# A change to a kernel

A Trainium2 kernel in raw Bass for eight cores. Each change is traced through the code before it is run; then its result is given, and at the end why.

## The inputs

The reference program's inputs, by name, type and shape, before any split over the cores:

~~~text
L0_attn_x: float32 [8, 256, 128]
L0_attn_Wq: float32 [16, 64, 128]
L0_attn_Wk: float32 [16, 64, 128]
L0_attn_Wv: float32 [16, 64, 128]
L0_attn_Wo: float32 [128, 1024]
L0_attn_bo: float32 [128]
L0_ffn_Wqkv: float32 [6, 128, 3072]
L0_ffn_q_scale: float32 [6, 64]
L0_ffn_k_scale: float32 [6, 64]
L0_ffn_Wo: float32 [6, 1024, 128]
L0_ffn_ln_g: float32 [6, 128]
L0_ffn_ln_b: float32 [6, 128]
L0_ffn_W1: float32 [6, 128, 682]
L0_ffn_b1: float32 [6, 682]
L0_ffn_W2: float32 [6, 341, 128]
L0_ffn_b2: float32 [6, 128]
L0_c: float32 [8, 128]
L0_wmod: float32 [128, 768]
L1_attn_Wq: float32 [128, 1024]
L1_attn_Wk: float32 [128, 1024]
L1_attn_Wv: float32 [128, 1024]
L1_attn_Wo: float32 [1024, 128]
L1_ffn_w_gate: float32 [352, 128]
L1_ffn_w_up: float32 [352, 128]
L1_ffn_w_down: float32 [128, 352]
L1_c: float32 [8, 128]
L1_wmod: float32 [128, 768]
~~~

## The kernel

This version passes the check below. Parts that the changes do not touch are left out, as marked.

~~~python
from contextlib import ExitStack
import numpy as np
import concourse.bass as bass
from concourse import mybir
ALU = mybir.AluOpType
ACT = mybir.ActivationFunctionType
AX = mybir.AxisListType
F32 = mybir.dt.float32
BF16 = mybir.dt.bfloat16
P = 128
NCORES = 8
S = 256
DH = 64
PAIRS = 8
INNER = PAIRS * P
DEPTH = 6
WIN = 32
# ... lines 18 to 22 left out
FIRST = 8
# ... lines 24 to 27 left out
MASKED = -1.0e30
# ... lines 29 to 31 left out
QUADS = PAIRS // 2
ITEMS = DEPTH * 2 * QUADS
QUARTER = DH // 4
ROTARY_ORDER = np.concatenate([np.arange(a, a + QUARTER) for a in (0, DH // 2, QUARTER, 3 * QUARTER)])
PARTNERS = [(i + QUARTER) % WIN for i in range(WIN)]
class Chain:
    def __init__(self, e, sem, base):
        self.e, self.sem, self.base, self.n = e, sem, base, 0
# ... lines 40 to 43 left out
def build(nc, xT, cT, wmod, bo, w0, w1, wl, f1, f2, cols, tabs, mask, mats, wgu, wd, out):
    ctx = ExitStack()
    with ctx:
        def sb(name, shape, dt=F32):
            return ctx.enter_context(nc.sbuf_tensor(name, shape, dt))
        def sem(name):
            return ctx.enter_context(nc.semaphore(name))
# ... lines 51 to 62 left out
        MSK = sb("MSK", [P, 2, P])
        MSKB = sb("MSKB", [P, 2, 2 * P], BF16)
        MAT = sb("MAT", [P, 5, P])
        IDB = sb("IDB", [P, P], BF16)
# ... lines 67 to 77 left out
        lpt = sb("lpt", [P, 2, 4 * DH])
        lk = sb("lk", [P, PAIRS, WIN + S])
# ... lines 80 to 88 left out
        qkT = sb("qkT", [P, PAIRS, 2, S])
        vb = sb("vb", [P, PAIRS, 2, P])
# ... lines 91 to 96 left out
        rs = sb("rs", [P, 2, 16])
# ... lines 98 to 107 left out
        pe_ = share(2048, 2, 1024)
        pn = share(4096, 2, 1024)
# ... lines 110 to 127 left out
        s_mat = [sem("s_mat0"), sem("s_mat1")]
# ... lines 129 to 131 left out
        s_co = sem("s_co")
# ... lines 133 to 143 left out
        s_m = sem("s_m")
        s_qk = sem("s_qk")
        s_sq = sem("s_sq")
        s_ssq = sem("s_ssq")
        s_t1 = sem("s_t1")
        s_ln = sem("s_ln")
        s_rn = sem("s_rn")
        s_pz = sem("s_pz")
        s_kn = sem("s_kn")
        s_vev = sem("s_vev")
        s_sc = sem("s_sc")
        s_mx = sem("s_mx")
        s_nb = sem("s_nb")
        s_exp = sem("s_exp")
        s_rs = sem("s_rs")
        s_pn = sem("s_pn")
        s_pt = sem("s_pt")
        s_av = sem("s_av")
        s_oev = sem("s_oev")
        s_wo = sem("s_wo")
        s_wl = [sem("s_wl0"), sem("s_wl1")]
        s_wf = [sem("s_wf0"), sem("s_wf1")]
        s_lt = sem("s_lt")
        s_sh = sem("s_sh")
        s_t2 = sem("s_t2")
        s_add = sem("s_add")
        s_vp = sem("s_vp")
        f_mid = sem("f_mid")
        f_cen = sem("f_cen")
        f_sq = sem("f_sq")
        f_xg = sem("f_xg")
        f_var = sem("f_var")
        f_ln = sem("f_ln")
        f_rs = sem("f_rs")
        f_n = sem("f_n")
        f_h = sem("f_h")
        f_gate = sem("f_gate")
        f_a = sem("f_a")
        f_out = sem("f_out")
        g_qk = sem("g_qk")
        g_vp = sem("g_vp")
        g_qev = sem("g_qev")
        g_vev = sem("g_vev")
        g_sc = sem("g_sc")
        g_d = sem("g_d")
        g_mx = sem("g_mx")
        g_exp = sem("g_exp")
# ... lines 191 to 196 stand in the diff
        g_pta = sem("g_pta")
        g_ptv = sem("g_ptv")
        g_av = sem("g_av")
        g_oev = sem("g_oev")
        g_wo = sem("g_wo")
        g_res = sem("g_res")
        l_res = sem("l_res")
        n_cen = sem("n_cen")
        n_sq = sem("n_sq")
        n_var = sem("n_var")
        n_ln = sem("n_ln")
        n_rs = sem("n_rs")
        n_xn = sem("n_xn")
        n_h = sem("n_h")
        n_diag = sem("n_diag")
        s_idle = sem("s_idle")
        n_row = sem("n_row")
        f_ge = sem("f_ge")
        f_gu = sem("f_gu")
        f_y = sem("f_y")
        q_abs = sem("q_abs")
        q_sgn = sem("q_sgn")
        q_op = [sem("q_op0"), sem("q_op1")]
        q_sc = sem("q_sc")
        q_sp = sem("q_sp")
        q_q = sem("q_q")
        q_t = sem("q_t")
        q_wt = sem("q_wt")
        q_gu = sem("q_gu")
        q_silu = sem("q_silu")
        q_mul = sem("q_mul")
        q_ev = sem("q_ev")
        q_y = sem("q_y")
        q_res = sem("q_res")
        COUNTERS = [g_av, g_d, g_exp, g_mx, g_oev, g_pn, g_pta, g_ptv, g_qev, g_qk, g_res, g_sc, g_tp,
                    g_vev, g_vp, g_w, g_wo, g_f]
        MEAN, CENTRE, ONES, IDN, HEADS2 = (MAT[:, i, :] for i in range(5))
        B_LN = 1
        B_EARLY = 0, 4
        HALVES = slice(0, HALF), slice(HALF, S)
        def keep_warm(e, bank, times):
            for _ in range(times):
                e.matmul(PS[:, bank, 0:P], idle[:, :], idle[:, :], start=True, stop=True)
# ... lines 240 to 253 left out
        def ln_apply(e, call, k, scale, offset, c=slice(0, S)):
            g, o = MOD[:, k, scale:scale + 1], MOD[:, k, offset:offset + 1]
            e.wait_ge(n_rs, call + 1)
            e.scalar_tensor_tensor(out=xc[:, c], in0=PS[:, B_LN, c], scalar=g, in1=xq[:, c],
                                   op0=ALU.mult, op1=ALU.mult).then_inc(n_xn, 1)
# ... lines 259 to 261 left out
            else:
                for h in range(2):
                    r = slice(h * DH, (h + 1) * DH)
                    i = e.tensor_scalar(XS[r, 0, h:h + S], xc[r, :], o[r, :], None, ALU.add)
                i.then_inc(n_h, 1)
        def rows_dve(e):
            for i, j in enumerate((4, 3)):
                x = e.tensor_scalar(diag[:, i, :], IDN, MOD[:, 1, j:j + 1], float(P), ALU.mult, ALU.mult)
# ... lines 270 to 292 left out
        def tokens_dve(e):
            e.wait_ge(n_rs, 5)
            for j, c in enumerate(HALVES):
                i = e.scalar_tensor_tensor(out=xc[:, c], in0=PS[:, B_LN, c], scalar=dev[:, j:j + 1], in1=rows[:, 0, :],
                                           op0=ALU.mult, op1=ALU.mult)
# ... lines 298 to 301 left out
        def mod_pe(e, k, columns, bank):
# ... lines 303 to 305 left out
            i.then_inc(s_m, 1)
        def mod_dve(e, chain, k, bank, a, b):
            chain(e.tensor_copy(MOD[:, k, a:b], PS[:, bank, a:b]))
            for j in range(a, b):
                g = MOD[:, k, j:j + 1]
                sg, ab = MT[:, 0:1, j // 3], MT[:, 1:2, j // 3]
                if j % 3 == 1:
                    chain(e.tensor_scalar(g, g, 1.0, None, ALU.add))
                if j % 3 == 2:
                    e.tensor_scalar(sg, g, 0.0, 2.0, ALU.is_ge, ALU.mult)
                    chain(e.scalar_tensor_tensor(out=ab, in0=g, scalar=-1.0, in1=g, op0=ALU.mult, op1=ALU.max))
                    e.tensor_scalar(sg, sg, -1.0, None, ALU.add)
                    chain(e.tensor_scalar(ab, ab, 0.25, None, ALU.max))
                    chain(e.tensor_tensor(g, sg, ab, ALU.mult))
        NS, LAST = PAIRS, 12
        HEADS = [(i // 2, slice(i % 2 * DH, (i % 2 + 1) * DH), slice(i * WIN, (i + 1) * WIN)) for i in range(4)]
        BY_VECTOR = 2
# ... lines 323 to 326 left out
        def steps(e, base, stages, beside=None):
            for s in range(NS + LAST):
                for stage, lag in stages:
                    if 0 <= s - lag < NS:
# ... lines 331 to 336 left out
        def rounds(order, after=()):
            for r in range(2 * DEPTH + 4):
                for stage, times, offset in order:
# ... lines 340 to 346 left out
        def local_pe(e):
# ... lines 348 to 365 left out
            def project_v(n):
                l, j, g = place(n)
                if g % 2 == 0:
# ... lines 369 to 376 left out
                    for b in range(4):
                        a = j * HALF + b * WIN
                        for i, (c, r, q) in enumerate(HEADS):
                            m = e.matmul(PS[q, B_V, b * P:(b + 1) * P].rearrange("p (a d) -> p a d", a=2),
                                         XS[:, l % 2, a:a + WIN], wv[:, i, :, :], start=True, stop=True)
                    m.then_inc(s_vp, 1)
            def norms(n):
# ... lines 384 to 389 left out
                for u in range(4):
                    for c, r, q in HEADS:
                        a = c * HALF + u * WIN
                        i = e.matmul(PS[q, B_NORM, 2 * HALF + u:2 * HALF + u + 1], sq[:, p, a:a + WIN],
                                     ONES[:, r.start:r.start + 1], start=True, stop=True)
                i.then_inc(s_ssq, 1)
            def scores(n):
# ... lines 397 to 401 left out
                e.matmul(PS[:, B_SCORE, 0:4 * DH], IDB[:, :], MSKB[:, j, :], start=True, stop=False,
                         skip_group_check=True)
                for u in range(4):
                    for c, r, q in HEADS:
                        a = j * HALF + u * WIN
                        i = e.matmul(PS[q, B_SCORE, u * DH:(u + 1) * DH],
                                     qk[r, p, c * HALF + u * WIN:c * HALF + (u + 1) * WIN],
                                     lk[r, 2 * g + c, a:a + 2 * WIN],
                                     start=False, stop=(u == 3), skip_group_check=True)
                i.then_inc(s_sc, 1)
            def values(n):
# ... lines 413 to 420 left out
                blocks_ = [(j, b, b * DH + WIN, DH if b < 3 else WIN, b * WIN) for b in range(4)]
                if j:
                    blocks_.append((0, 3, 0, WIN, 0))
                for s, (k, b, a, w, o) in enumerate(blocks_):
                    d = b * 4 * DH + g * DH
                    for c, r, q in HEADS:
                        i = e.matmul(PS[r, B_VALUES[c], o:o + w], lv_[q, l % 2, k, d:d + DH], lpt[q, p, a:a + w],
# ... lines 428 to 505 left out
        def local_act(e):
# ... lines 507 to 531 left out
            def exps(n, h):
# ... lines 533 to 538 left out
                for u in (2 * h, 2 * h + 1):
                    x = e.activation(pe_[:, p, u * DH:(u + 1) * DH], PS[:, B_SCORE, u * DH:(u + 1) * DH],
# ... lines 541 to 552 left out
                    e.wait_ge(s_wo, n - 1)
                a, b = B_VALUES
                e.activation(ot[:, p, :].rearrange("p (c n) -> p c n", c=2), PS[:, a:b + 1, 0:HALF],
                             ACT.Copy).then_inc(s_oev, 1)
            def spread(f):
                e.wait_ge(f_cen, f + 1)
                e.activation(c2[:, :], PS[:, B_FFN, 0:HALF], ACT.Square).then_inc(f_sq, 1)
            def deviation(f):
                e.wait_ge(f_var, f + 1)
                e.activation(rstd[:, :], PS[:, B_FFN, 0:HALF], ACT.Ln, bias=KC[:, 2:3]).then_inc(f_ln, 1)
                e.wait_ge(f_ln, f + 1)
                e.activation(rstd[:, :], rstd[:, :], ACT.Exp, scale=-0.5).then_inc(f_rs, 1)
            def gate_table(f):
                e.preload_act_table_set("gelu_and_others")
            def gates(f):
                l = f // 2
                e.wait_ge(f_gate, f + 1)
                if f:
                    e.wait_ge(f_gu, 3 * f)
                for i, (o, w) in enumerate(FCH):
                    b = l * NV + C_B1G + i
                    e.activation(ga[0:w, i, :], PS[0:w, B_FFN, i * HALF:(i + 1) * HALF], ACT.Gelu,
                                 bias=CO[0:w, b:b + 1]).then_inc(f_ge, 1)
                e.preload_act_table_set("natural_log_exp_and_others")
            def half_square(n):
                ln_square(e, 2, HALVES[0])
            def half_deviation(n):
                ln_deviation(e, 2, HALVES[0])
            def evac_early(t):
                e.wait_ge(s_early, t + 1)
                e.activation(qkT[:, t, :, 0:HALF],
                             PS[:, B_EARLY[t % 2], 0:2 * HALF].rearrange("p (i n) -> p i n", i=2), ACT.Copy)
                e.activation(vb[:, t, 0, :], PS[:, B_EARLY[t % 2], 2 * HALF:3 * HALF], ACT.Copy).then_inc(s_eev, 1)
            def magnitudes(n):
                e.wait_ge(s_add, ITEMS)
                quant_act(e, 2 + n)
                quant_sign(e, 2 + n)
            rounds([
                (norms, 4, -1), (exps_high, 4, -2), (evac_v, 4, -1), (evac_early, 8, -2), (evac, 4, -3),
                (squares, 4, 0), (magnitudes, 2, 0), (exps_low, 4, -1), (norms, 4, 0), (half_square, 1, 0),
                (exps_high, 4, -1), (evac_early, 8, -1), (evac_v, 4, 0), (half_deviation, 1, 0), (evac, 4, -2),
                (evac_early, 8, 0), (squares, 4, 1), (exps_low, 4, 0), (norms, 4, 1), (exps_high, 4, 0),
                (evac_v, 4, 1), (evac, 4, -1), (evac_early, 8, 1), (magnitudes, 2, 1), (squares, 4, 2),
                (exps_low, 4, 1), (exps_high, 4, 1), (evac_early, 8, 2), (spread, 1, -1), (norms, 4, 2),
# ... lines 597 to 603 stand in the diff
                if n >= 2:
                    e.wait_ge(s_add, n - 1)
                e.stream_shuffle(rt[:, p, :], PS[:, p, :], PARTNERS).then_inc(s_sh, 1)
            def rotary(n):
                l, j, g = place(n)
                p = n % 2
                e.wait_ge(s_sq, n + 1)
                if n % (2 * QUADS) == 0:
                    e.wait_ge(s_lt, 4 * (l + 1))
                table = LT[:, l % 2, 0:2, j * HALF:(j + 1) * HALF].unsqueeze(2).broadcast_to([P, 2, 2, HALF])
                e.tensor_tensor(t1[:, p, :].rearrange("p (i c n) -> p i c n", i=2, c=2),
                                PS[:, p, :].rearrange("p (i c n) -> p i c n", i=2, c=2), table,
                                ALU.mult).then_inc(s_t1, 1)
            def keys(n):
                l, j, g = place(n)
                p = n % 2
                e.wait_ge(s_rn, n + 1)
                if n >= 4:
                    e.wait_ge(s_exp, n - 3)
                e.tensor_scalar(rq[:, n % 4, :], rn[:, p, 2 * HALF:2 * HALF + 4], 1e12, None, ALU.min)
                e.wait_ge(s_add, n + 1)
                e.scalar_tensor_tensor(out=lk[:, 2 * g:2 * g + 2, WIN + j * HALF:WIN + (j + 1) * HALF],
                                       in0=rn[:, p, 0:2 * HALF].rearrange("p (c n) -> p c n", c=2), scalar=1e12,
                                       in1=qk[:, p, 2 * HALF:4 * HALF].rearrange("p (c n) -> p c n", c=2),
                                       op0=ALU.min, op1=ALU.mult).then_inc(s_kn, 1)
            def maxima(n):
                p = n % 2
                e.wait_ge(s_sc, n + 1)
                top = PS[:, B_SCORE, 4 * DH:4 * DH + 4]
                e.tensor_reduce(top, PS[:, B_SCORE, 0:4 * DH].rearrange("p (u k) -> p u k", u=4),
                                AX.X, ALU.max).then_inc(s_mx, 1)
                e.wait_ge(s_mx, n + 1)
                e.scalar_tensor_tensor(out=nb[:, p, :], in0=top, scalar=-1.0, in1=rq[:, n % 4, :],
                                       op0=ALU.mult, op1=ALU.mult).then_inc(s_nb, 1)
            def sums(n):
                p = n % 2
                e.wait_ge(s_exp, n + 1)
                if n >= 2:
                    e.wait_ge(s_pn, n - 1)
                e.reciprocal(rs[:, p, 0:4], sm[:, p, 0:4]).then_inc(s_rs, 1)
            def turn(n):
                p = n % 2
                e.wait_ge(s_pn, n + 1)
                if n >= 2:
                    e.wait_ge(s_av, n - 1)
                e.transpose(lpt[:, p, :], pn[:, p, 0:4 * DH]).then_inc(s_pt, 1)
            def middle(f):
                l, j = divmod(f, 2)
                e.wait_ge(s_wo, (f + 1) * QUADS)
                if f:
                    e.wait_ge(f_cen, f)
                for h in range(2):
                    r, a = slice(h * DH, (h + 1) * DH), j * HALF + h
                    i = e.tensor_tensor(RM[r, a:a + HALF], PS[r, B_WO, 0:HALF], XS[r, l % 2, a:a + HALF], ALU.add)
                i.then_inc(f_mid, 1)
            def gains(f):
                l = f // 2
                e.wait_ge(f_sq, f + 1)
                e.tensor_scalar(xg[:, :], PS[:, B_FFN, 0:HALF], CO[:, l * NV + C_G:l * NV + C_G + 1], None,
                                ALU.mult).then_inc(f_xg, 1)
            def normed(f):
                l = f // 2
                e.wait_ge(f_rs, f + 1)
                e.tensor_tensor(xg[:, :], xg[:, :], rstd[:, :], ALU.mult).then_inc(f_n, 1)
                e.wait_ge(f_n, f + 1)
                e.tensor_scalar(hl[:, :], xg[:, :], CO[:, l * NV + C_B:l * NV + C_B + 1], None,
                                ALU.add).then_inc(f_h, 1)
            def gated(f):
                l = f // 2
                e.wait_ge(f_a, f + 1)
                for i, (o, w) in enumerate(FCH):
                    b = l * NV + C_B1A + i
                    e.wait_ge(f_ge, 3 * f + i + 1)
                    if f:
                        e.wait_ge(f_y, f)
                    e.scalar_tensor_tensor(out=hg[0:w, i, :], in0=PS[0:w, B_V, i * HALF:(i + 1) * HALF],
                                           scalar=CO[0:w, b:b + 1], in1=ga[0:w, i, :],
                                           op0=ALU.add, op1=ALU.mult).then_inc(f_gu, 1)
            def finish(f):
                l, j = divmod(f, 2)
                e.wait_ge(f_y, f + 1)
                for h in range(2):
                    r, a = slice(h * DH, (h + 1) * DH), j * HALF + h
                    out = XS[r, (l + 1) % 2, a:a + HALF] if l + 1 < DEPTH else R[r, j * HALF:(j + 1) * HALF]
                    i = e.scalar_tensor_tensor(out=out, in0=PS[r, B_FFN, 0:HALF],
                                               scalar=CO[r, l * NV + C_B2:l * NV + C_B2 + 1],
                                               in1=RM[r, a:a + HALF], op0=ALU.add, op1=ALU.add)
                i.then_inc(f_out, 1)
            def join(n):
                e.wait_ge(f_out, 2 * DEPTH - 1 + n)
                c = HALVES[n]
                e.scalar_tensor_tensor(out=X[:, c], in0=R[:, c], scalar=MOD[:, 0, 5:6], in1=X[:, c],
# ... lines 696 to 701 stand in the diff
                    e.wait_ge(s_sc, ITEMS)
                for o in range(4 * n, 4 * n + 4):
                    quant(e, 2 + o // OPS, o % OPS)
            rounds([
# ... lines 706 to 712 stand in the diff
                (gated, 1, -1), (turn, 4, 1), (finish, 1, -1), (join, 2, 1), (keys, 4, 3)],
                (quantize, join, half_apply))
        def rotary_table(e, l, i):
            if l >= 2:
                e.wait_ge(s_t1, (l - 1) * 2 * QUADS)
            c = l * NV + (C_QS, C_KS, C_QSR, C_KSR)[i]
            e.tensor_scalar(LT[:, l % 2, i, :], TAB[:, i, :], CO[:, c:c + 1], None, ALU.mult).then_inc(s_lt, 1)
        def local_pool(e):
            def table(n):
                if n >= 4:
                    rotary_table(e, n // 4, n % 4)
            def rotated(n):
                l, j, g = place(n)
                p = n % 2
                if n % (2 * QUADS) == 0:
                    e.wait_ge(s_lt, 4 * (l + 1))
                e.wait_ge(s_sh, n + 1)
                table = LT[:, l % 2, 2:4, j * HALF:(j + 1) * HALF].unsqueeze(2).broadcast_to([P, 2, 2, HALF])
                x = rt[:, p, :].rearrange("p (i c n) -> p i c n", i=2, c=2)
                e.tensor_tensor(x, x, table, ALU.mult).then_inc(s_t2, 1)
            def add(n):
                p = n % 2
                e.wait_ge(s_t1, n + 1)
                e.wait_ge(s_t2, n + 1)
                if n >= 2:
                    e.wait_ge(s_sc, n - 1)
                e.tensor_tensor(qk[:, p, :], t1[:, p, :], rt[:, p, :], ALU.add).then_inc(s_add, 1)
            def divide(n):
                p = n % 2
                e.wait_ge(s_rs, n + 1)
                if n >= 2:
                    e.wait_ge(s_pt, n - 1)
                e.tensor_tensor(pn[:, p, 0:256].rearrange("p (g k) -> p g k", g=4),
                                pe_[:, p, 0:256].rearrange("p (g k) -> p g k", g=4),
                                rs[:, p, 0:4].unsqueeze(2).broadcast_to([P, 4, DH]), ALU.mult).then_inc(s_pn, 1)
            def signs(n):
                quant_pool(e, 2 + n)
            rounds([
                (rotated, 4, 0), (add, 4, 0), (table, 2, 4), (divide, 4, -1), (rotated, 4, 1), (add, 4, 1),
                (table, 2, 5), (signs, 2, 0), (divide, 4, 0), (rotated, 4, 2), (signs, 2, 1), (add, 4, 2),
                (divide, 4, 1), (rotated, 4, 3), (add, 4, 3), (divide, 4, 2)],
                (signs,))
        def score_bank(k, n, j):
# ... lines 756 to 758 left out
        def block_pe(e, k):
            new = slice(k * HALF, S)
            def project(t, n):
                if t == 0:
                    e.wait_ge(n_h, 3 * k + 1)
                    if k:
                        e.wait_ge(s_eev, PAIRS)
# ... lines 766 to 787 left out
            def scores(t, n):
# ... lines 789 to 793 left out
                for j in range(2):
                    for h in range(2):
                        r = slice(h * DH, (h + 1) * DH)
# ... lines 797 to 800 left out
            def turn(t, n):
                p = t % 2
                e.wait_ge(g_pn, FIRST + n + 1)
                e.wait_ge(g_pta, FIRST + n)
                e.wait_ge(g_ptv, FIRST + n)
                for h in range(2):
                    for kt in range(2):
                        for j in range(2):
                            o = kt * S + j * P
                            c = (2 * h + j) * S + kt * P
                            i = e.transpose(PS[:, 4 + h, o:o + P], pn[:, p, c:c + P], IDN)
                i.then_inc(g_tp, 1)
            def values(t, n):
# ... lines 814 to 817 left out
                for h in range(2):
                    for kt in range(2):
                        i = e.matmul(PS[h * DH:(h + 1) * DH, 6, 0:S],
                                     vb[:, t, kt, h * DH:(h + 1) * DH], pt[:, p, h, kt, :],
                                     start=(kt == 0), stop=(kt == 1), skip_group_check=True)
                i.then_inc(g_av, 1)
            def project_out(t, n):
# ... lines 825 to 828 left out
                i = e.matmul(PS[:, 7, 0:S], WB[:, 3 * INNER + t * P:3 * INNER + (t + 1) * P],
                             ot[:, p, :], start=(t == 0), stop=(t == NS - 1))
# ... lines 831 to 834 left out
            order = ([(scores, 1), (project, 0), (project_v, 0), (project_out, 6), (values, 4), (turn, 3)],
                     [(scores, 1), (project_v, 0), (project, 0), (project_out, 7), (values, 5), (turn, 4)])[k]
            steps(e, k * NS, order, fill)
        def block_act(e, k):
            new = slice(k * HALF, S)
            def evac_qk(t, n):
                e.wait_ge(g_qk, FIRST + n + 1)
                if k:
                    e.wait_ge(g_vp, FIRST + n + 1)
                    e.wait_ge(g_sc, FIRST + 2 * (n - PAIRS + 1))
# ... lines 845 to 852 left out
                e.wait_ge(g_exp, FIRST + n - 1)
                e.activation(s1[:, t % 2, 0:2 * S], PS[:, 2, :], ACT.Copy).then_inc(g_cp, 1)
            def evac_v(t, n):
                e.wait_ge(g_vp, FIRST + n + 1)
                e.wait_ge(g_av, FIRST + n - 7)
                if k:
                    e.wait_ge(g_qk, FIRST + n + 1)
                e.activation(vb[:, t, k:, :], new_values(k).rearrange("p (j d) -> p j d", d=P),
                             ACT.Copy).then_inc(g_vev, 1)
            def exps(t, n):
                p = t % 2
                e.wait_ge(g_d if k else g_mx, FIRST + (2 * n + 2 if k else n + 1))
                e.wait_ge(g_pn, FIRST + n - 1)
                e.wait_ge(g_w, FIRST + n - 1)
                if k == 0:
                    for g in range(4):
                        i = e.activation(pe_[:, p, g * S:(g + 1) * S], s1[:, p, g * S:(g + 1) * S],
                                         ACT.Exp, bias=nb[:, p, g:g + 1], scale=-SC0 * FILL,
                                         accum_out=sm[:, p, g:g + 1])
                    i.then_inc(g_exp, 1)
                else:
                    a, d = (v[:, p, :].rearrange("p (g k) -> p g k", k=4)[:, :, 1:4] for v in (al, dl))
                    e.wait_ge(g_dl, n - PAIRS + 1)
                    e.activation(a, d, ACT.Exp, scale=DH ** -0.5)
                    e.activation(pe_[:, p, :], s1[:, p, :], ACT.Exp,
                                 scale=DH ** -0.5).then_inc(g_exp, 1)
            def evac_pt(t, n):
                p = t % 2
                e.wait_ge(g_tp, FIRST + n + 1)
                e.wait_ge(g_av, FIRST + n - 1)
                e.activation(pt[:, p, 0, :, :].rearrange("p a n -> p (a n)"), PS[:, 4, :],
                             ACT.Copy).then_inc(g_pta, 1)
                if k and t < PAIRS - BY_VECTOR:
                    e.activation(pt[:, p, 1, :, :].rearrange("p a n -> p (a n)"), PS[:, 5, :],
                                 ACT.Copy).then_inc(g_ptv, 1)
            def evac_o(t, n):
                p = t % 2
                e.wait_ge(g_av, FIRST + n + 1)
                e.wait_ge(g_wo, FIRST + n - 1)
                e.activation(ot[:, p, :], PS[:, 6, 0:S], ACT.Copy).then_inc(g_oev, 1)
            def magnitudes(s):
                if s in WEIGHTS_ABS:
                    quant_act(e, WEIGHTS_ABS.index(s))
                    quant_sign(e, WEIGHTS_ABS.index(s))
# ... lines 897 to 902 stand in the diff
            def soft(t, n):
                p = t % 2
                chain = Chain(e, s_cs, before * SOFT[0] + (n - before) * SOFT[k])
                e.wait_ge(g_exp, FIRST + n - 1)
                if k == 0:
                    s1v = s1[:, p, :].rearrange("p (j n) -> p j n", j=2)
                    e.wait_ge(g_sc, FIRST + 2 * n + 2)
                    chain(e.tensor_scalar(s1v[:, 1, :], PS[:, 3, :], 0.0, None, ALU.is_equal))
                    e.wait_ge(g_cp, n + 1)
                    e.scalar_tensor_tensor(out=s1v[:, 0, :], in0=PS[:, 2, :], scalar=0.0, in1=s1v[:, 0, :],
                                           op0=ALU.is_equal, op1=ALU.subtract).then_inc(g_d, 1)
                    e.tensor_tensor(s1v[:, 1, :], s1v[:, 1, :], PS[:, 3, :], ALU.subtract).then_inc(g_d, 1)
                    e.wait_ge(g_d, FIRST + 2 * n + 2)
                    chain(e.tensor_reduce(mx[:, p, 0:4], s1[:, p, :].rearrange("p (g q) -> p g q", g=4),
                                          AX.X, ALU.min))
                    e.tensor_scalar(nb[:, p, :], mx[:, p, 0:4], SC0 * FILL, None, ALU.mult).then_inc(g_mx, 1)
                else:
                    for j in range(2):
                        e.wait_ge(g_sc, FIRST + 2 * n + j + 1)
                        i = e.tensor_reduce(bm[:, p, 8 * j:8 * j + 8],
                                            PS[:, score_bank(k, n, j), :].rearrange("p (g q) -> p g q", g=8),
                                            AX.X, ALU.max)
                    chain(i)
                    e.tensor_tensor_scan(mx[:, p, :], LIM[:, :], bm[:, p, :], 0.0, ALU.min, ALU.max).then_inc(g_mx, 1)
                    e.wait_ge(g_mx, FIRST + n + 1)
                    for j in range(2):
                        e.tensor_tensor(
                            s1[:, p, j * 512:(j + 1) * 512].rearrange("p (g q) -> p g q", g=8),
                            PS[:, score_bank(k, n, j), :].rearrange("p (g q) -> p g q", g=8),
                            mx[:, p, 8 * j:8 * j + 8].rearrange("p (g o) -> p g o", o=1)
                            .broadcast_to([P, 8, 64]), ALU.subtract).then_inc(g_d, 1)
                assert chain.n == SOFT[k]
            def weights(t, n):
                p = t % 2
                e.wait_ge(g_exp, FIRST + n + 1)
                e.wait_ge(g_pn, FIRST + n - 1)
                if k == 0:
                    e.reciprocal(rs[:, p, 0:4], sm[:, p, 0:4]).then_inc(g_w, 1)
                    return
                chain = Chain(e, s_cw, (n - before) * WGHT[k])
                chain(e.tensor_reduce(sm[:, p, :], pe_[:, p, :].rearrange("p (g q) -> p g q", g=16),
                                      AX.X, ALU.add))
                chain(e.tensor_tensor_scan(ls[:, p, :], al[:, p, :], sm[:, p, :], 0.0, ALU.mult, ALU.add))
                e.reciprocal(wt[:, p, :], ls[:, p, :]).then_inc(g_w, 1)
                assert chain.n == WGHT[k], chain.n
            def evac_pt(t, n):
                p = t % 2
                if k and t < PAIRS - BY_VECTOR:
                    return
                e.wait_ge(g_tp, FIRST + n + 1)
                e.wait_ge(g_av, FIRST + n - 1)
# ... lines 954 to 960 stand in the diff
                    e.tensor_tensor(pn[:, p, :].rearrange("p (g q) -> p g q", g=16),
                                    pe_[:, p, :].rearrange("p (g q) -> p g q", g=16),
                                    wt[:, p, :].unsqueeze(2).broadcast_to([P, 16, 64]), ALU.mult).then_inc(g_pn, 1)
            def residual(t, n):
                if t == NS - 1:
                    e.wait_ge(g_wo, FIRST + n + 1)
# ... lines 967 to 982 stand in the diff
                    v = [a[:, p, :].rearrange("p (g q) -> p g q", g=4) for a in (pn, pe_)]
                    f = rs[:, p, 0:4].rearrange("p (g o) -> p g o", o=1).broadcast_to([P, 4, S])
                else:
                    chain = Chain(e, s_cp, (n - before) * 3)
                    w, a, u = (v[:, p, :].rearrange("p (g k) -> p g k", k=4) for v in (wt, al, rs))
                    chain(e.tensor_tensor(u[:, :, 0:3], w[:, :, 0:3], a[:, :, 1:4], ALU.mult))
                    for i in (2, 1, 0):
                        j = e.tensor_tensor(w[:, :, i:i + 1], u[:, :, i:i + 1], w[:, :, i + 1:i + 2], ALU.mult)
                        if i:
                            chain(j)
                    j.then_inc(g_f, 1)
                    e.wait_ge(g_f, FIRST + n - before + 1)
                    v = [a[:, p, :].rearrange("p (g q) -> p g q", g=16) for a in (pn, pe_)]
                    f = wt[:, p, :].rearrange("p (g o) -> p g o", o=1).broadcast_to([P, 16, 64])
                if k and t >= PAIRS - BY_VECTOR:
                    return
                e.tensor_tensor(v[0], v[1], f, ALU.mult).then_inc(g_pn, 1)
            def steps_down(t, n):
                p = t % 2
                e.wait_ge(g_mx, FIRST + n + 1)
                m = mx[:, p, :].rearrange("p (g k) -> p g k", k=4)
                e.tensor_tensor(dl[:, p, :].rearrange("p (g k) -> p g k", k=4)[:, :, 1:4],
                                m[:, :, 0:3], m[:, :, 1:4], ALU.subtract).then_inc(g_dl, 1)
            def signs(s):
                if s in WEIGHTS_SIGN:
                    quant_pool(e, WEIGHTS_SIGN.index(s))
            order = ([(divide, 0)],
                     [(steps_down, 1), (divide, 2)])[k]
            steps(e, k * NS, order, signs if k == 0 else None)
        TOKENS, HIDDEN = 4, 6
        def job(n):
            if n < 3:
                return WG[:, n, :, :].rearrange("p k n -> p (k n)")
            return (WD, tok[:, 0:P], tok[:, P:S], hid[:, 0, :], hid[:, 1, :])[n - 3][:, :]
        def width(n):
            return QI if n == 3 or n >= HIDDEN else P if n >= TOKENS else S
        def blocks(x, n):
            return x[:, n % 2, 0:width(n)].rearrange("p (b q) -> p b q", q=BLOCK)
        def quant_act(e, n):
            x = job(n)
            if n < TOKENS:
                e.wait_ge(s_wq, 16 * 4)
            if n >= 2:
# ... lines 1026 to 1029 left out
        def quant_pool(e, n):
# ... lines 1031 to 1033 left out
            half = blk[:, n % 2, 2, 0:width(n) // BLOCK].unsqueeze(2).broadcast_to([P, width(n) // BLOCK, BLOCK])
            e.tensor_tensor(x, x, half, ALU.mult).then_inc(q_sp, 1)
        def quant(e, n, k):
# ... lines 1037 to 1043 left out
            if k == 1:
                e.wait_ge(done, before + 1)
                e.tensor_scalar(scale, scale, 1.0 / 6.0, 1e-12, ALU.mult, ALU.max).then_inc(done, 1)
            if k == 2:
                e.wait_ge(done, before + 2)
                e.tensor_scalar(half, scale, 0.5, None, ALU.mult).then_inc(q_sc, 1)
            if k == 3:
                e.reciprocal(inverse, scale).then_inc(done, 1)
            if k == 4:
                e.wait_ge(done, before + 3)
                e.tensor_tensor(blocks(mag, n), blocks(mag, n),
                                inverse.unsqueeze(2).broadcast_to([P, w // BLOCK, BLOCK]), ALU.mult).then_inc(done, 1)
# ... lines 1056 to 1058 left out
            if k == 6:
                e.tensor_scalar(t, a, 5.0, 2.0, ALU.is_gt, ALU.mult).then_inc(done, 1)
# ... lines 1061 to 1064 left out
            if k == 12:
                e.wait_ge(done, before + 11)
                e.scalar_tensor_tensor(out=c, in0=t, scalar=2.0, in1=c, op0=ALU.mult, op1=ALU.add).then_inc(done, 1)
            if k == 13:
                e.wait_ge(done, before + 12)
                e.wait_ge(q_sp, n + 1)
                e.tensor_tensor(job(n), c, sgn[:, p, 0:w], ALU.mult).then_inc(q_q, 1)
        def fp4_pe(e):
            e.wait_ge(q_q, TOKENS)
            for k in range(2):
                for i, (o, w) in enumerate(QCH):
                    x = e.transpose(PS[:, 4 + k, o:o + w], WG[0:w, i, k, :], IDN[0:w, 0:w])
            x.then_inc(q_t, 1)
            for i, (o, w) in enumerate(QCH):
                x = e.transpose(PS[0:w, 6, i * P:(i + 1) * P], WD[:, o:o + w], IDN)
            x.then_inc(q_t, 1)
            keep_warm(e, 0, 85)
            for j, c in enumerate(HALVES):
                e.wait_ge(q_q, TOKENS + j + 1)
                e.transpose(PS[:, 7, c], tok[:, c], IDN).then_inc(q_t, 1)
# ... lines 1085 to 1093 left out
            for j in range(2):
# ... lines 1095 to 1097 left out
                for i, (o, w) in enumerate(QCH):
                    x = e.transpose(PS[0:w, j, i * P:(i + 1) * P], hid[:, j, o:o + w], IDN)
# ... lines 1100 to 1136 left out
        def fp4_dve(e):
            def multiply(j):
                e.wait_ge(q_gu, 2 * j + 2)
                e.wait_ge(q_silu, j + 1)
                e.tensor_tensor(hid[:, j, :], PS[:, 4 + j, 0:QI], act_[:, j, :], ALU.mult).then_inc(q_mul, 1)
# ... lines 1142 to 1153 left out
            for j, c in enumerate(HALVES):
                e.wait_ge(q_y, j + 1)
                e.scalar_tensor_tensor(out=X[:, c], in0=PS[:, 6 + j, 0:P], scalar=MOD[:, 1, 5:6], in1=X[:, c],
                                       op0=ALU.mult, op1=ALU.add).then_inc(q_res, 1)
        block = ctx.enter_context(nc.Block())
        @block.sync
        def _(e):
            e.dma_start(X[:, :], xT).then_inc(s_x, 16)
            e.dma_start(MAT[:, 0:2, :], mats[:, 0:2, :]).then_inc(s_mat[0], 16)
# ... lines 1163 to 1178 left out
            e.dma_start(MAT[:, 2:5, :], mats[:, 2:5, :]).then_inc(s_mat[1], 16)
# ... lines 1180 to 1184 left out
            e.dma_start(CO[:, :], cols).then_inc(s_co, 16)
            e.dma_start(TAB[:, :, :], tabs).then_inc(s_co, 16)
            e.dma_start(MSK[:, :], mask).then_inc(s_co, 16)
# ... lines 1188 to 1191 left out
            e.wait_ge(g_wo, FIRST + NS)
# ... lines 1193 to 1204 left out
        def _(e):
            e.wait_ge(s_idle, 1)
            keep_warm(e, 0, 25)
            e.wait_ge(s_mat[0], 16)
# ... lines 1209 to 1212 left out
            e.wait_ge(s_m, 1)
            mod_pe(e, 0, (0, 1), 2)
            mod_pe(e, 0, (2, 3, 4, 5), 7)
            e.wait_ge(s_mat[1], 16)
# ... lines 1217 to 1244 left out
            ln_deviation(e, 1)
            local_act(e)
            ln_square(e, 3, HALVES[1])
            ln_deviation(e, 3, HALVES[1])
            rows_act(e)
            block_act(e, 1)
            tokens_act(e)
            fp4_act(e)
        @block.gpsimd
        def _(e):
            chain = Chain(e, s_pz, 0)
            chain(e.memset(lk[:, :, 0:WIN], 0.0))
            chain(e.memset(XS[DH:P, :, 0:1], 0.0))
            chain(e.memset(RM[DH:P, 0:1], 0.0))
            chain(e.memset(al[:, :, :], 0.0))
            chain(e.memset(LIM[:, :], BIG))
            chain(e.memset(LIM[:, 0:16:4], -BIG))
            chain(e.memset(WG[QCH[2][1]:P, 2, :, :], 0.0))
            assert chain.n == ZEROED
            e.wait_ge(s_co, 16 * 3)
            for i in range(4):
                rotary_table(e, 0, i)
            block_pool(e, 0)
            local_pool(e)
            block_pool(e, 1)
            fp4_pool(e)
        @block.vector
        def _(e):
            e.memset(idle[:, :], 0.0).then_inc(s_idle, 1)
            for i, v in enumerate((NFLOOR, NBIAS, LN_EPS)):
                x = e.memset(KC[:, i:i + 1], v)
            x.then_inc(s_kc, 1)
            chain = Chain(e, s_v, 0)
            e.wait_ge(s_c, 1)
            chain(e.tensor_scalar(CE[:, :], CE[:, :], 1.0, None, ALU.add))
            chain(e.reciprocal(CR[:, :], CE[:, :]))
            e.tensor_tensor(CE[:, :], CT[:, :], CR[:, :], ALU.mult).then_inc(s_m, 1)
            e.wait_ge(s_m, 2)
            mod_dve(e, chain, 0, 2, 0, 2)
            ln_apply(e, 0, 0, 1, 0)
            e.wait_ge(s_m, 3)
            mod_dve(e, chain, 0, 7, 2, 6)
            e.wait_ge(s_bo, 16)
            chain(e.tensor_tensor(BO[:, :], BO[:, :], MOD[:, 0, 2:3], ALU.mult))
# ... lines 1289 to 1302 stand in the diff
            tokens_dve(e)
            fp4_dve(e)
def _tables():
    half = np.arange(0, DH, 2, dtype=np.float32)
    inv = (np.float32(1.0) / np.float32(10000.0) ** (half / np.float32(DH))).astype(np.float32)
    tok = np.arange(S, dtype=np.float32)
    freq = np.concatenate([tok[:, None] * inv[None, :]] * 2, -1)
    base = ((half + np.float32(0.4 * DH)) / np.float32(1.4 * DH)).astype(np.float32)
    scale = (base[None, :] ** ((tok - S // 2) / (WIN // 2))[:, None]).astype(np.float32)
    scale = np.concatenate([scale, scale], -1)
    cos, sin = np.cos(freq), np.sin(freq)
    sign = np.where(np.arange(DH) < DH // 2, -1.0, 1.0).astype(np.float32)
    qk = np.float32(8.0)
    tabs = [cos * scale * qk, cos / scale, sin * scale * sign * qk, sin / scale * sign]
    return np.stack([np.tile(t.T[ROTARY_ORDER], (2, 1)) for t in tabs], 1).astype(np.float32)
def _mask():
    i, j = np.arange(WIN)[:, None], np.arange(2 * WIN)[None, :]
    band = np.where((j < i) | (j > i + WIN), MASKED, 0.0)
    m = np.zeros((4, WIN, 2, 2, 2 * WIN), np.float32)
    m[:] = band[None, :, None, None, :]
    m[0, :, 0, :, :WIN] = MASKED
    return m.reshape(P, 2, P)
def _mats():
    ones = np.kron(np.eye(2), np.ones((DH, DH)))
    mean = np.full((P, P), 1.0 / P)
    heads = np.tile(ones[:, ::DH], (1, DH))
    return np.stack([mean, np.eye(P) - mean, ones, np.eye(P), heads], 1).astype(np.float32)
def kernel(**inputs):
    import concourse.bacc as _bacc
    from concourse.bass_utils import run_bass_kernel_spmd as _run
    a = {k: np.asarray(v) for k, v in inputs.items()}
    def chunks(w):
        return w.reshape(-1, P, w.shape[-1]).transpose(1, 0, 2).reshape(P, -1)
    w0 = np.concatenate([a["L0_attn_W" + n].reshape(INNER, P).T for n in "qkv"]
                        + [chunks(a["L0_attn_Wo"].T)], 1)
    w1 = np.concatenate([a["L1_attn_W" + n] for n in "qkv"] + [chunks(a["L1_attn_Wo"])], 1)
    qk = a["L0_ffn_Wqkv"][:, :, :2 * INNER].reshape(DEPTH, P, 2 * INNER // DH, DH)[..., ROTARY_ORDER]
    wl = np.concatenate([qk.reshape(DEPTH, P, 2 * INNER), a["L0_ffn_Wqkv"][:, :, 2 * INNER:],
                         np.stack([chunks(w) for w in a["L0_ffn_Wo"]])], 2)
    cols = np.zeros((P, DEPTH, NV), np.float32)
    cols[:, :, C_G], cols[:, :, C_B], cols[:, :, C_B2] = (a["L0_ffn_" + n].T for n in ("ln_g", "ln_b", "b2"))
    for i, (o, w) in enumerate(FCH):
        cols[:w, :, C_B1A + i] = a["L0_ffn_b1"][:, o:o + w].T
        cols[:w, :, C_B1G + i] = a["L0_ffn_b1"][:, FI + o:FI + o + w].T
    for c, n in ((C_QS, "q_scale"), (C_KS, "k_scale")):
        v = a["L0_ffn_" + n].T
        cols[:, :, c] = np.concatenate([v[ROTARY_ORDER]] * 2)
        partner = np.concatenate([v[DH // 2:], v[:DH // 2]])
# ... lines 1351 to 1369 left out
~~~

## The check

Each version is built for the chip and then run in the instruction-level simulator with its race detector on. The run must end, and the outputs must be finite and agree with the reference within bounds. A version can fail by a data race, a semaphore race, a deadlock, NaN or inf, wrong values, a read of memory that it has not written, or a refusal by the build. The simulator fills memory that was never written with NaN and refuses most reads of bytes that still belong to an earlier tile.

## Change 1, to the kernel above

~~~diff
--- before.py
+++ after.py
@@ -191,6 +191,7 @@
         g_w = sem("g_w")
         g_f = sem("g_f")
         g_dl = sem("g_dl")
+        s_band = sem("s_band")
         g_cp = sem("g_cp")
         g_pn = sem("g_pn")
         g_tp = sem("g_tp")
@@ -597,7 +598,7 @@
                 (evac_early, 8, 3), (evac_v, 4, 2), (deviation, 1, -1), (gate_table, 1, -1), (squares, 4, 3),
                 (evac, 4, 0), (evac_early, 8, 4), (gates, 1, -1), (exps_low, 4, 2), (evac_early, 8, 5)],
                 (evac_early, magnitudes, half_square, half_deviation))
-        def local_dve(e):
+        def local_dve(e, chain):
             def partners(n):
                 p = n % 2
                 e.wait_ge(s_qk, n + 1)
@@ -696,6 +697,10 @@
                                        op0=ALU.mult, op1=ALU.add).then_inc(l_res, 1)
             def half_apply(n):
                 ln_apply(e, 2, 1, 1, 0, HALVES[0])
+            def second_mod(n):
+                if n == 0:
+                    e.wait_ge(s_m, 4)
+                    mod_dve(e, chain, 1, 7, 0, 6)
             def quantize(n):
                 if n == 0:
                     e.wait_ge(s_ssq, ITEMS)
@@ -706,7 +711,7 @@
                 (partners, 4, 0), (quantize, 7, -1), (sums, 4, -2), (join, 2, 0), (maxima, 4, -1), (rotary, 4, 0),
                 (quantize, 7, 0), (turn, 4, -2), (keys, 4, 0), (sums, 4, -1),
                 (partners, 4, 1), (half_apply, 1, 0), (maxima, 4, 0), (rotary, 4, 1), (turn, 4, -1),
-                (keys, 4, 1), (sums, 4, 0), (partners, 4, 2), (maxima, 4, 1),
+                (keys, 4, 1), (second_mod, 1, 0), (sums, 4, 0), (partners, 4, 2), (maxima, 4, 1),
                 (quantize, 7, 1), (quantize, 7, 2), (middle, 1, -1), (rotary, 4, 2), (turn, 4, 0),
                 (quantize, 7, 3), (sums, 4, 1), (gains, 1, -1), (quantize, 7, 4), (keys, 4, 2),
                 (partners, 4, 3), (normed, 1, -1), (maxima, 4, 2), (quantize, 7, 5), (rotary, 4, 3),
@@ -897,6 +902,15 @@
             order = ([(evac_v, 1), (copy_scores, 1), (evac_pt, 4), (evac_qk, 0), (exps, 2), (evac_o, 4)],
                      [(evac_qk, 0), (evac_v, 0), (evac_o, 5), (evac_pt, 4), (exps, 1)])[k]
             steps(e, k * NS, order, magnitudes if k == 0 else None)
+        def masks(e):
+            e.wait_ge(s_co, 16 * 3)
+            e.wait_ge(s_mat[1], 16)
+            for j in range(2):
+                e.tensor_copy(MSKB[:, j, :].rearrange("p (u k) -> p u k", u=4),
+                              MSK[:, 1:2, 0:DH].broadcast_to([P, 4, DH])).then_inc(s_band, 1)
+            e.wait_ge(s_band, 2)
+            e.memset(MSKB[:, 0, 0:WIN], MASKED)
+            e.tensor_copy(IDB[:, :], IDN)
         def block_dve(e, k):
             SOFT, WGHT = (2, 1), (0, 2)
             before = k * NS
@@ -954,7 +968,15 @@
                 e.tensor_copy(pt[:, p, 1, :, :].rearrange("p a n -> p (a n)"),
                               PS[:, 5, :]).then_inc(g_ptv, 1)
             def divide(t, n):
-                if t >= PAIRS - BY_VECTOR:
+                if k == 0:
+                    if t == PAIRS - 1:
+                        p = t % 2
+                        e.wait_ge(g_w, FIRST + n + 1)
+                        e.wait_ge(g_tp, FIRST + n - 1)
+                        e.tensor_tensor(pn[:, p, :].rearrange("p (g q) -> p g q", g=4),
+                                        pe_[:, p, :].rearrange("p (g q) -> p g q", g=4),
+                                        rs[:, p, 0:4].unsqueeze(2).broadcast_to([P, 4, S]), ALU.mult).then_inc(g_pn, 1)
+                elif t >= PAIRS - BY_VECTOR:
                     p = t % 2
                     e.wait_ge(g_f, FIRST + n - before + 1)
                     e.wait_ge(g_tp, FIRST + n - 1)
@@ -967,16 +989,20 @@
                     e.scalar_tensor_tensor(out=X[:, :], in0=PS[:, 7, 0:S], scalar=MOD[:, k, 2:3], in1=X[:, :],
                                            op0=ALU.mult, op1=ALU.add).then_inc(g_res, 1)
             def quantize(s):
+                if s == NS + 1:
+                    masks(e)
                 for o in range(WEIGHTS_PER_STEP * (s - WEIGHTS_FROM), WEIGHTS_PER_STEP * (s - WEIGHTS_FROM + 1)):
                     if 0 <= o < 2 * OPS:
                         quant(e, o // OPS, o % OPS)
-            order = ([(residual, 7), (evac_pt, 3), (soft, 0), (weights, 1)],
+            order = ([(residual, 7), (evac_pt, 3), (soft, 0), (weights, 1), (divide, 1)],
                      [(divide, 3), (residual, 5), (soft, 0), (evac_pt, 4), (weights, 1)])[k]
             steps(e, k * NS, order, quantize if k == 0 else None)
         def block_pool(e, k):
             before = k * NS
             def divide(t, n):
                 p = t % 2
+                if k == 0 and t == PAIRS - 1:
+                    return
                 e.wait_ge(g_w, FIRST + n + 1)
                 e.wait_ge(g_tp, FIRST + n - 1)
                 if k == 0:
@@ -1289,14 +1315,7 @@
             chain(e.tensor_scalar(X[:, :], X[:, :], BO[:, :], None, ALU.add))
             block_dve(e, 0)
             ln_apply(e, 1, 0, 4, 3)
-            for j in range(2):
-                chain(e.tensor_copy(MSKB[:, j, :].rearrange("p (u k) -> p u k", u=4),
-                                    MSK[:, 1:2, 0:DH].broadcast_to([P, 4, DH])))
-            chain(e.memset(MSKB[:, 0, 0:WIN], MASKED))
-            e.tensor_copy(IDB[:, :], IDN)
-            e.wait_ge(s_m, 4)
-            mod_dve(e, chain, 1, 7, 0, 6)
-            local_dve(e)
+            local_dve(e, chain)
             rows_dve(e)
             ln_apply(e, 3, 1, 1, 0, HALVES[1])
             block_dve(e, 1)
~~~

### Trace

1. The diff, hunk by hunk.
 - Hunk 1 adds semaphore `s_band`.
 - Hunk 2 gives `local_dve` the argument `chain`.
 - Hunk 3 adds `second_mod`, which waits for `s_m` 4 and reads PSUM bank 7 into `MOD[:, 1, 0:6]`.
 - Hunk 4 puts `(second_mod, 1, 0)` after `(keys, 4, 1)`.
 - Hunk 5 adds `masks`: MSKB, IDB, `s_band`.
 - Hunk 6 makes VectorE `divide` handle t = 7 of block 0: pn, pe_, rs, `g_pn`.
 - Hunk 7 calls `masks` at s == 9, adds `(divide, 1)` to block 0's Vector order and makes Pool skip t = 7.
 - Hunk 8 removes three chained writes, the IDB copy and the second `mod_dve` from the main Vector body, and passes `chain`.

2. `s_band`. The two copies each add 1, so `e.wait_ge(s_band, 2)` needs both. Only VectorE increments it, and `masks` runs at one value of s. No second call can reuse the value. The copy of slot 0 is complete before the memset overwrites `MSKB[:, 0, 0:WIN]`.

3. Inputs of `masks`. MSK arrives with the third `s_co` DMA, and `e.wait_ge(s_co, 16 * 3)` needs all three loads. IDN is `MAT[:, 3, :]`, covered by `s_mat[1]` at 16. Both DMAs are issued from the sync queue, and Pool already waits for `s_co` 48 before block 0. The copy covers [P, 4, 64] on both sides. A bf16 write into SBUF is legal. These lines close the reads.

4. Does the PE see the final memset and IDB? Neither carries an increment. Local scores need keys, whose `s_kn` increment comes much later on VectorE. The Trainium skill describes VectorE's queue as strict FIFO, so that later completion covers them. The old IDB copy also carried no increment of its own. MSKB and IDB are separate `sb` allocations, so block 0 does not alias them by name.

5. `second_mod`. At n = 0 the Vector order is partners(0), join/quantize slots, rotary(0), keys(0), partners(1), rotary(1), keys(1), then `mod_dve`. maxima(0) also precedes it; sums(0) and turn(0) follow it. Can the PE reuse bank 7 first? values(0) needs lpt from turn(0), behind the read in the Vector queue, and the output projection needs values. A bank used by those two is therefore protected. The numbers of B_V, B_NORM, B_SCORE, B_VALUES, B_WO and B_FFN are on left-out lines, so the printed lines do not decide this. MOD row 1 is first needed by half_apply near the end of the local rounds, and `join` uses row 0. The chain continues with the same object and keeps its count. The removed block takes three increments off `s_v`; no printed line on another engine waits for `s_v`.

6. The Vector `divide(7)`: operands. Step s = 8 runs evac_pt(5), weights(7), divide(7). weights(7) writes `rs[:, 1, 0:4]` and raises `g_w` to 16, and the divide waits for FIRST + 8 = 16. pe_ slot 1 was written by exps(7), which weights(7) awaited through `g_exp` 16. pn slot 1 was last read by turn(5), and `g_tp` 14 covers turns 0 to 5. Shapes are [P, 4, 256] on all operands, in SBUF. Data for n = 7 itself is ordered.

7. Progress. turn(5) needs `g_pn` 14, from Pool n = 0..5, and `g_ptv` 13, from evac_pt(4) at s = 7. Nothing there depends on divide(7), so no cycle appears.

8. Count of `g_pn`. Starting at 8, Pool n = 0 gives 9, n = 3 gives 12, n = 5 gives 14. Pool now supplies n = 0..6 and VectorE supplies n = 7; together they reach 16. The total is right. Is the order of the last two increments fixed?

9. Pool's divide(6) waits for `g_w` 15 and `g_tp` 13, then multiplies pn slot 0. VectorE's divide(7) waits for `g_w` 16 and `g_tp` 14. The value 16 of `g_w` comes from VectorE's own weights(7). weights(7) waits for `g_pn` FIRST + 6 = 14, which proves Pool n = 5 only. exps(7) also asks for 14. `g_tp` 14 proves turn(5), which again proves `g_pn` 14. evac_pt(5) proves the same turn. None requires Pool n = 6.

10. Consequence at the consumer. turn(6) runs `e.wait_ge(g_pn, FIRST + n + 1)` with 8 + 7 = 15. From 14, either Pool n = 6 or VectorE n = 7 can supply that value. If VectorE arrives first, turn(6) may transpose pn slot 0 while Pool still writes it. turn(6)'s other waits, `g_pta` 14 and `g_ptv` 14, concern turn(5)'s evacuation and do not exclude this.

11. Does another path order Pool n = 6 before VectorE n = 7? Pool's `signs` raises `q_sp`, and quant's k == 13 waits for it. That would help only if a sign job follows Pool divide(6) and its wait precedes s = 8 on VectorE. WEIGHTS_FROM, WEIGHTS_PER_STEP and WEIGHTS_SIGN are left out. Such an accident of placement is not shown.

12. Compare block 1, where `g_pn` also has two producers. VectorE's divide(14) waits for `g_f` 15, raised by Pool's own chain for t = 6. That chain comes after Pool's t = 5 multiply and sits in its queue behind it, with further chained waits. The hand-over there is tied to Pool. In block 0 the only comparable wait is on `g_w`, which Pool never increments, so that protection is missing.

13. Later `g_pn` waits: turn(7) needs 16, so both producers have arrived. exps(8) needs 15, long after that in the block's hand-over. The ambiguity sits at turn(6) alone.

14. Forecast. Masks and operands close; bank 7 and hidden `s_v` waits remain smaller unknowns. The strongest finding is that threshold 15 of `g_pn` can be met by either of two unordered increments from Pool and VectorE. Typical timing may let Pool win, since both start near exps(7), but no wait makes it so. The race detector is expected to report a semaphore race at that wait, with the pn data race as its companion.

Verdict before the run: it fails with a semaphore race (chance of passing: 24 in 100).

### Result

The version failed with a semaphore race.

~~~text
SemaphoreRace: DVE (I-7495) increments semaphore 176:g_pn from 15 to 16 and is not ordered after PE (I-435)'s wait for it >= 15, which can be met by Pool (I-6705) (incremented it to 15) and also by this update: on hardware the wait may pass after either.
~~~

## Trying a fix

Steps 9 and 10 found it: `turn(6)` on PE waits for `g_pn` 15, meant for Pool's n = 6, while DVE's `divide` at t = 7 makes 15 to 16 unordered. Waiting there for `g_pn` FIRST + n = 15 puts it after the counted Pool increment.

~~~diff
--- before.py
+++ after.py
@@ -973,4 +973,5 @@
                         p = t % 2
                         e.wait_ge(g_w, FIRST + n + 1)
+                        e.wait_ge(g_pn, FIRST + n)
                         e.wait_ge(g_tp, FIRST + n - 1)
                         e.tensor_tensor(pn[:, p, :].rearrange("p (g q) -> p g q", g=4),
~~~

Only Pool can now supply 15, and VectorE adds 16 afterwards; the total stays 16. Pool's n = 6 needs weights(6) and turn(4), both independent of this divide, so a cycle is unlikely unless a sign job on left-out lines closes one. Block 1 starts behind VectorE's weights(8). The delayed read of bank 7 in `second_mod` and left-out waits on `s_v` may still hide a second fault. Chance of passing: 71 in 100.

The patched version passed the check.

The run confirms that waiting for 15 settles the order, and that neither the bank 7 read, the unseen `s_v` waits nor the sign jobs the forecast guessed at hid a second fault here; the patched version was not run on a chip. The patch cures the fault. It gives up the overlap of Pool's n = 6 multiply with VectorE's. A separate counter for VectorE's product, awaited by turn(7), is another way; the waits on `g_pn` in block 1 would then have to count one less, and this was not run. The sentence on block 1 in the forecast names the wrong product: `weights(8)` is itself block 1's first, and VectorE's block 0 ends after `weights(7)` and divide(7).

## Why change 1 failed

The rule behind the message: an increment that could also meet a wait is safe when it is ordered after the wait, or after the increments that the wait counted. In the passing kernel Pool alone raised this counter in block 0, in its own queue order.

A chip would be exposed: if VectorE finished first, turn(6) could transpose pn slot 0 while Pool still wrote it, giving wrong values. How often was not measured.

The trace in hindsight. The verdict was right. Steps 9 and 10 decided it, and both hold: what VectorE's divide(7) awaits proves Pool only up to n = 5. Step 5 rested on left-out bank numbers and step 11 on left-out `WEIGHTS_*` constants; the message settles step 11, since no hidden path ordered the pair. The patched version adds only one wait, so its pass answers the doubts about bank 7 and the missing `s_v` increments for the simulator. Step 14 is wrong that both multiplies start near exps(7): Pool's n = 6 waits for weights(6), which needs only exps(6), while VectorE's waits for weights(7), which needs exps(7). The pn overlap named as companion was not reported; with the added wait, turn(6) can pass only after Pool's n = 6, which orders it too.

To carry over. When one iteration of a loop moves to another engine but keeps the old counter, check each wait on it: unless the waiting engine is already ordered after the increments that the wait counts, each increment that it does not count must be ordered after that wait, or after the increments that the wait counted. Here the waits before the moved increment proved Pool's work one round short of that.
